# A change to a kernel

A Trainium2 kernel in raw Bass. Each change is traced through the code before it is run; then its result is given, and at the end why.

## The inputs

From the reference program:

~~~python
kernel_name = 'mk_xattn_ffn_d1_seqx_r2_3bedf5'
~~~

The reference program's inputs, by name, type and shape:

~~~text
x: float32 [4, 2048, 512]
ctx_1024: float32 [4, 154, 512]
L0_xattn_Wq: float32 [512, 1024]
L0_xattn_Wkv: float32 [512, 2048]
L0_xattn_Wout: float32 [1024, 512]
L0_xattn_bout: float32 [512]
L0_ffn_w1: float32 [2048, 512]
L0_ffn_b1: float32 [2048]
L0_ffn_w2: float32 [512, 2048]
L0_ffn_b2: float32 [512]
L0_ffn_gamma: float32 [512]
L0_ffn_beta: float32 [512]
~~~

## The kernel

This version passes the check below.

~~~python
import concourse.bass as bass
from concourse import mybir
from contextlib import ExitStack
FP32 = mybir.dt.float32
BF16 = mybir.dt.bfloat16
I16 = mybir.dt.int16
ALU = mybir.AluOpType
ACT = mybir.ActivationFunctionType
AX = mybir.AxisListType
P = 128
B, S, D = 4, 2048, 512
HID = 2048
KV = 154
INNER = 1024
T = B * S // P
KD, KH, KI = D // P, HID // P, INNER // P
HALF = HID // 2
BODY = 8
TURNS = T // BODY
TAIL = KV - P
NB = B * (TAIL + 1)
WELEMS = HID * D
EPS = 1e-5
QMAX = 127.0
OFFSET = 2 ** 14
ROUND = 1.5 * 2 ** 23
MAGIC = ROUND + OFFSET
def block_program(nc, x, ctxT, wvT, wout, bout, w1T, b1, w2T, b2, gamma, beta, out, tail_rows):
    es = ExitStack()
    with es:
        def sb(name, shape, dt=FP32):
            return es.enter_context(nc.sbuf_tensor(name, shape, dt))
        def ps(name, shape, dt=FP32):
            return es.enter_context(nc.psum_tensor(name, shape, dt))
        def sem(name):
            return es.enter_context(nc.semaphore(name))
        w1q = sb("w1q", [P, KD, HID], BF16)
        w2q = sb("w2q", [P, KH, D], BF16)
        gamma_b = sb("gamma_b", [P, D])
        beta_b = sb("beta_b", [P, D])
        b2_b = sb("b2_b", [P, D])
        bout_b = sb("bout_b", [P, D])
        b1_b = sb("b1_b", [P, HID])
        attn = sb("attn", [P, 4 * B, D])
        ident = sb("ident", [P, P], BF16)
        x1 = sb("x1", [P, 8, D])
        xb = sb("xb", [P, 8, D])
        hx = sb("hx", [P, 4, D])
        xqT = sb("xqT", [P, 2, KD, P], BF16)
        hid = sb("hid", [P, 2, HID])
        hround = sb("hround", [P, 2, HID])
        hqT = sb("hqT", [P, 2, KH, P], BF16)
        y = sb("y", [P, 4, D])
        stat6 = sb("stat6", [P, 8, 6])
        mv = sb("mv", [P, 8, 2])
        var_e = sb("var_e", [P, 8])
        rstd = sb("rstd", [P, 8])
        xmax = sb("xmax", [P, 8])
        xstep = sb("xstep", [P, 8])
        xscale = sb("xscale", [P, 8])
        xdeq = sb("xdeq", [P, 8])
        hmax = sb("hmax", [P, 8])
        hstep = sb("hstep", [P, 8])
        hscale = sb("hscale", [P, 8])
        hdeq = sb("hdeq", [P, 8])
        neg_half = sb("neg_half", [P, 1])
        flat = xb[:, 2:8, :].rearrange("p r n -> p (r n)")
        ctx = flat[:, 0:KD * B * KV].rearrange("p (k n) -> p k n", k=KD)
        ctx_tail = flat[:, KD * B * KV:KD * (B * KV + NB)]\
            .rearrange("p (k n) -> p k n", k=KD)
        raw = sb("raw", [P, 2 * KI, D])
        wv_raw, wout_raw = raw[:, 0:KI, :], raw[:, KI:2 * KI, :]
        w2_raw = raw[:, :, :].rearrange("p k n -> p (k n)")
        w1_raw = [hid, hround]
        wvo = hqT[:, :, :, :].rearrange("p a k n -> p (a k n)").bitcast(FP32)\
            .rearrange("p (k n) -> p k n", k=KD)
        tail_out = y[0:NB, 0, :]
        pick_mean = y[0:NB, 1, 0:P]
        wpart = sb("wpart", [P, 2, 16])
        wsum = sb("wsum", [P, 2])
        wmean = sb("wmean", [P, 2])
        wscale = sb("wscale", [P, 2])
        ones = sb("ones", [P, P])
        p_ffn1 = ps("p_ffn1", [P, HID])
        p_hT = ps("p_hT", [P, KH, P], BF16)
        p_xT = ps("p_xT", [P, KD, 2 * P], BF16)
        p_y = ps("p_y", [P, D])
        p_mean = p_xT[:, :, :].rearrange("p k n -> p (k n)").bitcast(FP32)
        p_wsum = p_hT[:, :, :].rearrange("p k n -> p (k n)").bitcast(FP32)
        ins_loaded = [sem(f"ins_loaded{i}") for i in range(KI)]
        ctx_loaded = sem("ctx_loaded")
        w1_loaded = [sem(f"w1_loaded{k}") for k in range(2)]
        w2_loaded = [sem(f"w2_loaded{k}") for k in range(4)]
        vec_loaded = sem("vec_loaded")
        b1_loaded = sem("b1_loaded")
        ones_set, ident_set = sem("ones_set"), sem("ident_set")
        wvo_done, wvo_copied = sem("wvo_done"), sem("wvo_copied")
        ctx_means, tail_gathered = sem("ctx_means"), sem("tail_gathered")
        attn_done, attn_copied = sem("attn_done"), sem("attn_copied")
        mean_done, mean_copied = sem("mean_done"), sem("mean_copied")
        pick_set = sem("pick_set")
        tail_stored = sem("tail_stored")
        attn_spread = [sem(f"attn_spread{b}") for b in range(B)]
        wparts_done = [sem(f"wparts_done{j}") for j in range(2)]
        wsum_done = [sem(f"wsum_done{j}") for j in range(2)]
        wtotal_done = [sem(f"wtotal_done{j}") for j in range(2)]
        wmean_done = [sem(f"wmean_done{j}") for j in range(2)]
        wscale_done = [sem(f"wscale_done{j}") for j in range(2)]
        wround_act = [sem(f"wround_act{j}") for j in range(2)]
        wround_dve = [sem(f"wround_dve{j}") for j in range(2)]
        wq_ready = [sem(f"wq_ready{j}") for j in range(2)]
        x_loaded = [sem(f"x_loaded{r}") for r in range(8)]
        x1_ready, xb_ready = sem("x1_ready"), sem("xb_ready")
        bn_done, stats_ready = sem("bn_done"), sem("stats_ready")
        var_e_done, rstd_ready = sem("var_e_done"), sem("rstd_ready")
        xstd_done, xgamma_done, xnormed = sem("xstd_done"), sem("xgamma_done"), sem("xnormed")
        xmax_done, xstep_done, xscale_ready = sem("xmax_done"), sem("xstep_done"), sem("xscale_ready")
        xdeq_ready, xround_done = sem("xdeq_ready"), sem("xround_done")
        xT_done, xqT_ready = sem("xT_done"), sem("xqT_ready")
        ffn1_done, bias_done, gelu_done = sem("ffn1_done"), sem("bias_done"), sem("gelu_done")
        hmax_done, hstep_done, hscale_ready = sem("hmax_done"), sem("hstep_done"), sem("hscale_ready")
        hdeq_ready, hround_done = sem("hdeq_ready"), sem("hround_done")
        hT_done, hqT_ready = sem("hT_done"), sem("hqT_ready")
        ffn2_done, y_ready = sem("ffn2_done"), sem("y_ready")
        y_stored = [sem(f"y_stored{r}") for r in range(4)]
        def col(t, c):
            return t[:, c % 8:c % 8 + 1]
        def live(i, c, ahead):
            return not isinstance(i, int) or 0 <= BODY * i + c + ahead < T
        def run(eng, step, first=0):
            for c in range(first, BODY):
                step(0, c)
            with eng.Fori(1, TURNS - 1) as i:
                for c in range(BODY):
                    step(i, c)
            for c in range(BODY):
                step(TURNS - 1, c)
            for c in range(3):
                step(TURNS, c)
        def w_piece(j, n):
            return w1_raw[n // 2][:, n % 2, :] if j == 0 else w2_raw[:, n * HID:(n + 1) * HID]
        def wq_piece(j, n):
            return w1q[:, n, :] if j == 0 else w2q[:, 4 * n:4 * n + 4, :].rearrange("p k n -> p (k n)")
        block = es.enter_context(nc.Block())
        @block.sync
        def _(sp):
            def load_x(t):
                sp.dma_start(x1[:, t, :], x[t * P:(t + 1) * P, :]).then_inc(x_loaded[t], 16)
            for k in range(KI):
                sp.dma_start(wv_raw[:, k, :], wvT[k * P:(k + 1) * P, :]).then_inc(ins_loaded[k], 16)
            sp.dma_start(bout_b[:, :], bout.partition_broadcast(P)).then_inc(vec_loaded, 16)
            for k in range(2):
                for h in range(2):
                    sp.dma_start(w1_raw[k][:, h, :], w1T[(2 * k + h) * P:(2 * k + h + 1) * P, :])\
                        .then_inc(w1_loaded[k], 16)
            for v, t in ((gamma_b, gamma), (beta_b, beta), (b2_b, b2)):
                sp.dma_start(v[:, :], t.partition_broadcast(P)).then_inc(vec_loaded, 16)
            for t in range(6):
                load_x(t)
            def load_w2(k):
                sp.dma_start(raw[:, 4 * k:4 * k + 4, :],
                             w2T[k * 4 * P:(k + 1) * 4 * P, :].rearrange("(k p) n -> p k n", p=P))\
                    .then_inc(w2_loaded[k], 16)
            def spread_tail(b):
                mean = tail_rows[B * TAIL + b, :]
                sp.dma_start(attn[0:TAIL, 4 * b + 1, :], tail_rows[b * TAIL:(b + 1) * TAIL, :])\
                    .then_inc(attn_spread[b], 16)
                sp.dma_start(attn[TAIL:P, 4 * b + 1, :], mean.partition_broadcast(P - TAIL))\
                    .then_inc(attn_spread[b], 16)
                for r in ((2, 3) if b else (3,)):
                    sp.dma_start(attn[:, 4 * b + r, :], mean.partition_broadcast(P))\
                        .then_inc(attn_spread[b], 16)
            sp.wait_ge(wvo_done, 4)
            for k in range(4):
                load_w2(k)
            sp.dma_start(b1_b[:, :], b1.partition_broadcast(P)).then_inc(b1_loaded, 16)
            sp.wait_ge(attn_copied, 1)
            sp.dma_start(tail_rows, tail_out).then_inc(tail_stored, 16)
            sp.wait_ge(tail_stored, 16)
            spread_tail(0)
            load_x(6)
            load_x(7)
            for b in range(1, B):
                spread_tail(b)
            def step(i, c):
                s = BODY * i + c
                if live(i, c, 8):
                    sp.wait_ge(xb_ready, s + 1)
                    sp.dma_start(x1[:, c, :], x[bass.ds((s + 8) * P, P), :]).then_inc(x_loaded[c], 16)
                if live(i, c, -3):
                    sp.wait_ge(y_ready, s - 2)
                    sp.dma_start(out[bass.ds((s - 3) * P, P), :], y[:, (c - 3) % 4, :])\
                        .then_inc(y_stored[(c - 3) % 4], 16)
            run(sp, step)
            for r in range(4):
                sp.wait_ge(y_stored[r], 16 * (T // 4))
        @block.gpsimd
        def _(pool):
            pool.memset(ones[:, :], 1.0).then_inc(ones_set, 1)
            pool.memset(neg_half[:, :], -0.5).then_inc(ones_set, 1)
            pool.memset(ident[:, :], 0.0).then_inc(ident_set, 1)
            pool.wait_ge(ident_set, 1)
            pool.affine_select(out=ident[:, :], in_=ident[:, :], compare_op=ALU.not_equal, fill=1.0,
                               base=0, pattern=[[-1, P]], channel_multiplier=1).then_inc(ident_set, 1)
            pool.memset(pick_mean, 0.0).then_inc(pick_set, 1)
            pool.wait_ge(pick_set, 1)
            pool.affine_select(out=pick_mean, in_=pick_mean, compare_op=ALU.not_equal, fill=1.0,
                               base=-(B * TAIL), pattern=[[0, P]], channel_multiplier=1).then_inc(pick_set, 1)
            def add_attention(i, c):
                tok, r = (i, c + 2) if c + 2 < BODY else (i + 1, c + 2 - BODY)
                if isinstance(tok, int):
                    tok = tok % TURNS
                at = 2 * tok + r if r < 2 else 4 * (tok // 2) + 2
                if isinstance(tok, int):
                    a = attn[:, at, :]
                else:
                    a = attn[:, bass.ds(at, 1), :].rearrange("p a n -> p (a n)")
                pool.tensor_tensor(x1[:, c, :], x1[:, c, :], a, ALU.add).then_inc(x1_ready, 1)
            def factor(t, c):
                pool.tensor_scalar(col(var_e, c), mv[:, c % 8, 1:2], 1.0 + EPS, EPS * EPS,
                                   ALU.mult, ALU.add).then_inc(var_e_done, 1)
                pool.wait_ge(var_e_done, t + 1)
                pool.tensor_tensor(col(rstd, c), col(var_e, c), neg_half[:, :], ALU.pow)\
                    .then_inc(rstd_ready, 1)
            def affine(t, c):
                h = hx[:, c % 4, :]
                pool.wait_ge(xstd_done, t + 1)
                pool.tensor_tensor(h, h, gamma_b[:, :], ALU.mult).then_inc(xgamma_done, 1)
                pool.wait_ge(xgamma_done, t + 1)
                pool.tensor_tensor(h, h, beta_b[:, :], ALU.add).then_inc(xnormed, 1)
            def round_h(t, c):
                pool.wait_ge(xscale_ready, t + 1)
                pool.tensor_tensor(col(xdeq, c), col(xstep, c), wmean[:, 0:1], ALU.mult)\
                    .then_inc(xdeq_ready, 1)
                h = hx[:, c % 4, :]
                pool.tensor_scalar(h, h, col(xscale, c), MAGIC, ALU.mult, ALU.add)\
                    .then_inc(xround_done, 1)
            def hidden_deq(t, c):
                pool.tensor_tensor(col(hdeq, c), col(hstep, c), wmean[:, 1:2], ALU.mult)\
                    .then_inc(hdeq_ready, 1)
            def add_b2(t, c, slot_used):
                pool.wait_ge(xstd_done, t + 1)
                if slot_used:
                    pool.wait_ge(y_ready, t - 7)
                pool.tensor_tensor(xb[:, c % 8, :], x1[:, c % 8, :], b2_b[:, :], ALU.add)\
                    .then_inc(xb_ready, 1)
            def first_sum(t):
                pool.wait_ge(x_loaded[t], 16)
                add_attention(0, t)
            def first_factor(t):
                pool.wait_ge(stats_ready, t + 1)
                factor(t, t)
            pool.wait_ge(ones_set, 2)
            pool.wait_ge(mean_copied, 1)
            first_sum(0)
            first_sum(1)
            first_factor(0)
            pool.wait_ge(vec_loaded, 64)
            affine(0, 0)
            first_factor(1)
            pool.wait_ge(wmean_done[0], 1)
            round_h(0, 0)
            first_sum(2)
            first_sum(3)
            round_h(1, 1)
            first_factor(2)
            first_sum(4)
            first_factor(3)
            affine(2, 2)
            round_h(2, 2)
            affine(3, 3)
            first_sum(5)
            round_h(3, 3)
            first_factor(4)
            pool.wait_ge(wmean_done[1], 1)
            pool.wait_ge(hstep_done, 1)
            hidden_deq(0, 0)
            add_b2(0, 0, False)
            affine(4, 4)
            first_sum(6)
            first_factor(5)
            add_b2(1, 1, False)
            pool.wait_ge(attn_copied, 1 + B)
            for b in range(B):
                pool.wait_ge(attn_spread[b], 64 if b else 48)
            round_h(4, 4)
            first_sum(7)
            def step(i, c):
                s = BODY * i + c
                if live(i, c, 1) and live(i, c, -4):
                    round_h(s + 1, c + 1)
                n, r = i + (c + 6) // BODY, (c + 6) % BODY
                if live(i, c, -2) and live(i, c, -3):
                    pool.wait_ge(hstep_done, s - 1)
                if live(i, c, 6):
                    pool.wait_ge(x_loaded[r], 16 * (n + 1))
                if live(i, c, 4):
                    pool.wait_ge(stats_ready, s + 5)
                if live(i, c, -2) and live(i, c, -3):
                    hidden_deq(s - 2, c - 2)
                if live(i, c, 6):
                    add_attention(n, r)
                if live(i, c, 4):
                    factor(s + 4, c + 4)
                if live(i, c, 0):
                    add_b2(s, c, live(i, c, -8))
                if live(i, c, 3):
                    affine(s + 3, c + 3)
            run(pool, step, 2)
        @block.scalar
        def _(act):
            for k in range(KI):
                act.dma_start(wout_raw[:, k, :], wout[k * P:(k + 1) * P, :]).then_inc(ins_loaded[k], 16)
            act.dma_start(ctx[:, :, :], ctxT.rearrange("(k p) n -> p k n", p=P)).then_inc(ctx_loaded, 16)
            for m in range(KD):
                act.wait_ge(wvo_done, m + 1)
                nc.scalar.activation(wvo[:, m, :], p_ffn1[:, m * D:(m + 1) * D], ACT.Copy)\
                    .then_inc(wvo_copied, 1)
            def round_weights(j, n):
                act.wait_ge(wscale_done[j], 1)
                nc.scalar.activation(wq_piece(j, n).bitcast(I16), w_piece(j, n), ACT.Copy,
                                     scale=wscale[:, j:j + 1]).then_inc(wround_act[j], 1)
            def evac_x(t, c):
                act.wait_ge(xT_done, t + 1)
                nc.scalar.activation(xqT[:, c % 2, :, :], p_xT[:, :, 0:P].bitcast(I16),
                                     ACT.Copy, bias=-float(OFFSET)).then_inc(xqT_ready, 1)
            round_weights(0, 0)
            round_weights(0, 1)
            act.wait_ge(mean_done, 1)
            nc.scalar.activation(attn[:, 2, :], p_mean, ACT.Copy).then_inc(mean_copied, 1)
            for n in range(8):
                if n % 2 == 0:
                    act.wait_ge(w2_loaded[n // 2], 16)
                if n >= 1:
                    act.wait_ge(wparts_done[1], n)
                nc.scalar.activation(y[:, 2:4, :], raw[:, 2 * n:2 * n + 2, :], ACT.Abs,
                                     accum_out=wpart[:, 1, n:n + 1]).then_inc(wparts_done[1], 1)
            evac_x(0, 0)
            round_weights(1, 0)
            round_weights(1, 1)
            def gelu(t, c, h):
                act.wait_ge(bias_done, 2 * t + h + 1)
                g = hid[:, c % 2, h * HALF:(h + 1) * HALF]
                nc.scalar.activation(g, g, ACT.Gelu).then_inc(gelu_done, 1)
            gelu(0, 0, 0)
            evac_x(1, 1)
            gelu(0, 0, 1)
            round_weights(1, 3)
            def step(i, c):
                s = BODY * i + c
                if live(i, c, -2):
                    for h in range(2):
                        act.wait_ge(hT_done, 2 * (s - 2) + h + 1)
                        if h == 0 and live(i, c, -4):
                            act.wait_ge(ffn2_done, s - 3)
                        nc.scalar.activation(hqT[:, c % 2, 8 * h:8 * h + 8, :],
                                             p_hT[:, 8 * h:8 * h + 8, :].bitcast(I16),
                                             ACT.Copy, bias=-float(OFFSET)).then_inc(hqT_ready, 1)
                if live(i, c, -1):
                    act.wait_ge(hscale_ready, s)
                    if live(i, c, -3):
                        act.wait_ge(hT_done, 2 * (s - 2))
                    nc.scalar.activation(hround[:, (c - 1) % 2, :], hid[:, (c - 1) % 2, :], ACT.Copy,
                                         scale=col(hscale, c - 1), bias=MAGIC).then_inc(hround_done, 1)
                if live(i, c, 0):
                    gelu(s, c, 0)
                if live(i, c, 1):
                    if live(i, c, -1):
                        act.wait_ge(ffn1_done, 2 * s)
                    evac_x(s + 1, c + 1)
                if live(i, c, 0):
                    gelu(s, c, 1)
            run(act, step, 1)
        @block.vector
        def _(dve):
            dve.wait_ge(ctx_loaded, 16)
            for b in range(B):
                nc.vector.tensor_reduce(ctx_tail[:, :, B * TAIL + b], ctx[:, :, b * KV:(b + 1) * KV], AX.X, ALU.add)\
                    .then_inc(ctx_means, 1)
                nc.vector.tensor_copy(ctx_tail[:, :, b * TAIL:(b + 1) * TAIL],
                                      ctx[:, :, b * KV + P:(b + 1) * KV]).then_inc(tail_gathered, 1)
            dve.wait_ge(ctx_means, B)
            nc.vector.tensor_scalar(ctx_tail[:, :, B * TAIL:NB], ctx_tail[:, :, B * TAIL:NB],
                                    1.0 / KV, None, ALU.mult).then_inc(tail_gathered, 1)
            def mean(j, parts):
                dve.wait_ge(wparts_done[j], parts)
                nc.vector.tensor_reduce(wsum[:, j:j + 1], wpart[:, j, 0:parts], AX.X, ALU.add)\
                    .then_inc(wsum_done[j], 1)
                dve.wait_ge(wtotal_done[j], 1)
                nc.vector.tensor_scalar(wmean[:, j:j + 1], p_wsum[:, j * D:j * D + 1], 1.0 / WELEMS, EPS,
                                        ALU.mult, ALU.max).then_inc(wmean_done[j], 1)
                dve.wait_ge(wmean_done[j], 1)
                nc.vector.reciprocal(wscale[:, j:j + 1], wmean[:, j:j + 1]).then_inc(wscale_done[j], 1)
            def round_weights(j, n):
                dve.wait_ge(wscale_done[j], 1)
                nc.vector.tensor_scalar(wq_piece(j, n).bitcast(I16), w_piece(j, n), wscale[:, j:j + 1], None,
                                        ALU.mult).then_inc(wround_dve[j], 1)
            def clip(j, n):
                nc.vector.tensor_scalar(wq_piece(j, n), wq_piece(j, n).bitcast(I16), -1.0, 1.0, ALU.max, ALU.min)\
                    .then_inc(wq_ready[j], 1)
            for k in range(2):
                dve.wait_ge(w1_loaded[k], 32)
                nc.vector.tensor_reduce(wpart[:, 0, 8 * k:8 * k + 8],
                                        w1_raw[k][:, :, :].rearrange("p h (a n) -> p (h a) n", n=D),
                                        AX.X, ALU.add, apply_absolute_value=True).then_inc(wparts_done[0], 8)
            mean(0, 16)
            round_weights(0, 2)
            round_weights(0, 3)
            dve.wait_ge(wround_dve[0], 1)
            clip(0, 2)
            dve.wait_ge(vec_loaded, 16)
            dve.wait_ge(attn_done, 1)
            nc.vector.tensor_tensor(tail_out, p_y[0:NB, :], bout_b[0:NB, :], ALU.add).then_inc(attn_copied, 1)
            def attn_rows(b):
                dve.wait_ge(attn_done, b + 2)
                nc.vector.tensor_tensor(attn[:, 4 * b, :], p_ffn1[:, b * D:(b + 1) * D], bout_b[:, :], ALU.add)\
                    .then_inc(attn_copied, 1)
            def standardise(t, c):
                nc.vector.tensor_scalar(hx[:, c % 4, :], x1[:, c % 8, :],
                                        mv[:, c % 8, 0:1], col(rstd, c),
                                        ALU.subtract, ALU.mult).then_inc(xstd_done, 1)
            def h_max(t, c):
                dve.wait_ge(xnormed, t + 1)
                nc.vector.tensor_reduce(col(xmax, c), hx[:, c % 4, :], AX.X, ALU.max,
                                        apply_absolute_value=True).then_inc(xmax_done, 1)
            def h_step(t, c):
                dve.wait_ge(xmax_done, t + 1)
                nc.vector.tensor_scalar(col(xstep, c), col(xmax, c), EPS, 1.0 / QMAX,
                                        ALU.max, ALU.mult).then_inc(xstep_done, 1)
            def statistics(t, c):
                dve.wait_ge(x1_ready, t + 1)
                nc.vector.bn_stats(stat6[:, c % 8, :], x1[:, c % 8, :]).then_inc(bn_done, 1)
            def first_stats(t):
                statistics(t, t)
                dve.wait_ge(bn_done, t + 1)
                nc.vector.bn_aggr(mv[:, t, :], stat6[:, t, :]).then_inc(stats_ready, 1)
            def first_standardise(t):
                dve.wait_ge(rstd_ready, t + 1)
                standardise(t, t)
            def first_scale(t):
                h_max(t, t)
                h_step(t, t)
                dve.wait_ge(xstep_done, t + 1)
                nc.vector.reciprocal(col(xscale, t), col(xstep, t)).then_inc(xscale_ready, 1)
            def first_affine(t):
                h = hx[:, t, :]
                dve.wait_ge(xstd_done, t + 1)
                nc.vector.tensor_tensor(h, h, gamma_b[:, :], ALU.mult).then_inc(xgamma_done, 1)
                dve.wait_ge(xgamma_done, t + 1)
                nc.vector.tensor_tensor(h, h, beta_b[:, :], ALU.add).then_inc(xnormed, 1)
            def bias(c, s, h):
                dve.wait_ge(ffn1_done, 2 * s + h + 1)
                nc.vector.scalar_tensor_tensor(hid[:, c % 2, h * HALF:(h + 1) * HALF],
                                               p_ffn1[:, h * HALF:(h + 1) * HALF], col(xdeq, c),
                                               b1_b[:, h * HALF:(h + 1) * HALF], ALU.mult, ALU.add)\
                    .then_inc(bias_done, 1)
            def gelu_max(t, c):
                dve.wait_ge(gelu_done, 2 * (t + 1))
                nc.vector.tensor_reduce(col(hmax, c), hid[:, c % 2, :], AX.X, ALU.max,
                                        apply_absolute_value=True).then_inc(hmax_done, 1)
                dve.wait_ge(hmax_done, t + 1)
                nc.vector.tensor_scalar(col(hstep, c), col(hmax, c), EPS, 1.0 / QMAX,
                                        ALU.max, ALU.mult).then_inc(hstep_done, 1)
                dve.wait_ge(hstep_done, t + 1)
                nc.vector.reciprocal(col(hscale, c), col(hstep, c)).then_inc(hscale_ready, 1)
            dve.wait_ge(wround_dve[0], 2)
            clip(0, 3)
            for n in range(2):
                dve.wait_ge(wround_act[0], n + 1)
                clip(0, n)
            attn_rows(0)
            first_stats(0)
            first_stats(1)
            first_standardise(0)
            attn_rows(1)
            first_scale(0)
            first_standardise(1)
            first_affine(1)
            mean(1, 8)
            first_scale(1)
            first_stats(2)
            attn_rows(2)
            attn_rows(3)
            first_stats(3)
            first_standardise(2)
            dve.wait_ge(b1_loaded, 16)
            dve.wait_ge(xdeq_ready, 1)
            bias(0, 0, 0)
            first_standardise(3)
            bias(0, 0, 1)
            first_scale(2)
            gelu_max(0, 0)
            dve.wait_ge(xdeq_ready, 2)
            bias(1, 1, 0)
            bias(1, 1, 1)
            first_scale(3)
            first_stats(4)
            round_weights(1, 2)
            for n in range(2):
                dve.wait_ge(wround_act[1], n + 1)
                clip(1, n)
            dve.wait_ge(wround_act[1], 3)
            clip(1, 3)
            dve.wait_ge(wround_dve[1], 1)
            clip(1, 2)
            dve.wait_ge(xT_done, 1)
            first_standardise(4)
            gelu_max(1, 1)
            first_stats(5)
            dve.wait_ge(xdeq_ready, 3)
            dve.wait_ge(hround_done, 1)
            bias(2, 2, 0)
            bias(2, 2, 1)
            first_scale(4)
            dve.wait_ge(xT_done, 2)
            first_standardise(5)
            first_stats(6)
            first_stats(7)
            def step(i, c):
                s = BODY * i + c
                if live(i, c, 3):
                    dve.wait_ge(rstd_ready, s + 4)
                    if live(i, c, -1):
                        dve.wait_ge(xT_done, s)
                    standardise(s + 3, c + 3)
                if live(i, c, -3):
                    dve.wait_ge(ffn2_done, s - 2)
                    dve.wait_ge(hdeq_ready, s - 2)
                    dve.wait_ge(xb_ready, s - 2)
                    if live(i, c, -7):
                        dve.wait_ge(y_stored[(c - 3) % 4], 16 * (2 * i + (c - 3) // 4))
                    nc.vector.scalar_tensor_tensor(y[:, (c - 3) % 4, :], p_y[:, :], col(hdeq, c - 3),
                                                   xb[:, (c - 3) % 8, :], ALU.mult, ALU.add)\
                        .then_inc(y_ready, 1)
                if live(i, c, -1):
                    gelu_max(s - 1, c - 1)
                if live(i, c, 0):
                    dve.wait_ge(xdeq_ready, s + 1)
                    if live(i, c, -2):
                        dve.wait_ge(hround_done, s - 1)
                    bias(c, s, 0)
                if live(i, c, 2):
                    h_max(s + 2, c + 2)
                if live(i, c, 5):
                    statistics(s + 5, c + 5)
                if live(i, c, 2):
                    h_step(s + 2, c + 2)
                if live(i, c, 0):
                    bias(c, s, 1)
                if live(i, c, 2):
                    dve.wait_ge(xstep_done, s + 3)
                    if live(i, c, 5):
                        dve.wait_ge(bn_done, s + 6)
                    nc.vector.reciprocal(col(xscale, c + 2), col(xstep, c + 2)).then_inc(xscale_ready, 1)
                if live(i, c, 5):
                    nc.vector.bn_aggr(mv[:, (c + 5) % 8, :], stat6[:, (c + 5) % 8, :]).then_inc(stats_ready, 1)
            run(dve, step, 3)
        @block.tensor
        def _(pe):
            def transpose_h(t, c):
                pe.wait_ge(xround_done, t + 1)
                low = hx[:, c % 4, :].bitcast(BF16).rearrange("p (n two) -> p n two", two=2)[:, :, 0]
                for k in range(KD):
                    tr = nc.tensor.transpose(p_xT[:, k, 0:P], low[:, k * P:(k + 1) * P], ident[:, :])
                tr.then_inc(xT_done, 1)
            for k in range(KI):
                pe.wait_ge(ins_loaded[k], 32)
                for m in range(KD):
                    mm = nc.tensor.matmul(p_ffn1[:, m * D:(m + 1) * D], wv_raw[:, k, m * P:(m + 1) * P],
                                          wout_raw[:, k, :], start=(k == 0), stop=(k == KI - 1))
                    if k == KI - 1:
                        mm.then_inc(wvo_done, 1)
            pe.wait_ge(ones_set, 1)
            pe.wait_ge(wsum_done[0], 1)
            nc.tensor.matmul(p_wsum[:, 0:1], ones[:, :], wsum[:, 0:1], start=True, stop=True)\
                .then_inc(wtotal_done[0], 1)
            pe.wait_ge(tail_gathered, B + 1)
            for k in range(KD):
                pe.wait_ge(wvo_copied, k + 1)
                mm = nc.tensor.matmul(p_y[0:NB, :], ctx_tail[:, k, :], wvo[:, k, :],
                                      start=(k == 0), stop=(k == KD - 1))
            mm.then_inc(attn_done, 1)
            for b in range(B):
                for k in range(KD):
                    mm = nc.tensor.matmul(p_ffn1[:, b * D:(b + 1) * D], ctx[:, k, b * KV:b * KV + P],
                                          wvo[:, k, :], start=(k == 0), stop=(k == KD - 1))
                    if b == 0 and k == 1:
                        pe.wait_ge(pick_set, 2)
                        pe.wait_ge(attn_copied, 1)
                        nc.tensor.matmul(p_mean, pick_mean, tail_out, start=True, stop=True)\
                            .then_inc(mean_done, 1)
                    if b == B - 1 and k == 1:
                        pe.wait_ge(ident_set, 2)
                        transpose_h(0, 0)
                        pe.wait_ge(wsum_done[1], 1)
                        nc.tensor.matmul(p_wsum[:, D:D + 1], ones[:, :], wsum[:, 1:2], start=True, stop=True)\
                            .then_inc(wtotal_done[1], 1)
                mm.then_inc(attn_done, 1)
            def step(i, c):
                s = BODY * i + c
                if live(i, c, -2):
                    pe.wait_ge(hround_done, s - 1)
                    if not live(i, c, -3):
                        pe.wait_ge(wmean_done[1], 1)
                    else:
                        pe.wait_ge(hqT_ready, 2 * (s - 2))
                    low = hround[:, c % 2, :].bitcast(BF16).rearrange("p (n two) -> p n two", two=2)[:, :, 0]
                    for k in range(KH):
                        tr = nc.tensor.transpose(p_hT[:, k, :], low[:, k * P:(k + 1) * P], ident[:, :])
                        if k % 8 == 7:
                            tr.then_inc(hT_done, 1)
                if live(i, c, 0):
                    if not live(i, c, -1):
                        pe.wait_ge(wq_ready[0], KD)
                    pe.wait_ge(xqT_ready, s + 1)
                    for n in range(4):
                        if not live(i, c, -1):
                            pe.wait_ge(attn_copied, 2 + n)
                        if n % 2 == 0 and live(i, c, -1):
                            pe.wait_ge(bias_done, 2 * (s - 1) + n // 2 + 1)
                        for k in range(KD):
                            mm = nc.tensor.matmul(p_ffn1[:, n * D:(n + 1) * D], xqT[:, c % 2, k, :],
                                                  w1q[:, k, n * D:(n + 1) * D], start=(k == 0), stop=(k == KD - 1))
                        if n % 2 == 1:
                            mm.then_inc(ffn1_done, 1)
                if live(i, c, 1):
                    pe.wait_ge(xqT_ready, s + 1)
                    transpose_h(s + 1, c + 1)
                if live(i, c, -2):
                    if not live(i, c, -3):
                        pe.wait_ge(wq_ready[1], 4)
                    else:
                        pe.wait_ge(y_ready, s - 2)
                    for k in range(KH):
                        if k % 8 == 0:
                            pe.wait_ge(hqT_ready, 2 * (s - 2) + k // 8 + 1)
                        mm = nc.tensor.matmul(p_y[:, :], hqT[:, c % 2, k, :], w2q[:, k, :],
                                              start=(k == 0), stop=(k == KH - 1))
                    mm.then_inc(ffn2_done, 1)
            run(pe, step)
def kernel(x, ctx_1024, L0_xattn_Wq, L0_xattn_Wkv, L0_xattn_Wout, L0_xattn_bout,
           L0_ffn_w1, L0_ffn_b1, L0_ffn_w2, L0_ffn_b2, L0_ffn_gamma, L0_ffn_beta):
    import numpy as np
    import concourse.bacc as bacc
    from concourse.bass_utils import run_bass_kernel_spmd
    f = np.ascontiguousarray
    ctx = np.asarray(ctx_1024)
    arrays = {
        "x": f(np.roll(np.asarray(x).reshape(B * S, D), -2 * P, axis=0)),
        "ctxT": f(ctx.reshape(B * KV, D).T),
        "wvT": f(np.asarray(L0_xattn_Wkv)[:, INNER:].T),
        "wout": f(np.asarray(L0_xattn_Wout)),
        "bout": f(np.asarray(L0_xattn_bout)),
        "w1T": f(np.asarray(L0_ffn_w1).T),
        "b1": f(np.asarray(L0_ffn_b1)),
        "w2T": f(np.asarray(L0_ffn_w2).T),
        "b2": f(np.asarray(L0_ffn_b2)),
        "gamma": f(np.asarray(L0_ffn_gamma)),
        "beta": f(np.asarray(L0_ffn_beta)),
    }
    nc = bacc.Bacc("TRN2", target_bir_lowering=False, num_devices=1)
    args = {n: nc.dram_tensor(n, a.shape, mybir.dt.from_np(a.dtype), kind="ExternalInput").ap()
            for n, a in arrays.items()}
    out = nc.dram_tensor("out", (B * S, D), FP32, kind="ExternalOutput").ap()
    tail_rows = nc.dram_tensor("tail_rows", (NB, D), FP32, kind="Internal").ap()
    block_program(nc, out=out, tail_rows=tail_rows, **args)
    r = run_bass_kernel_spmd(nc, [arrays], core_ids=[0])
    return np.roll(np.asarray(r.results[0]["out"]), 2 * P, axis=0).reshape(B, S, D)
~~~

## The check

Each version is built for the chip and then run in the instruction-level simulator with its race detector on. The run must end, and the outputs must be finite and agree with the reference within bounds. A version can fail by a data race, a semaphore race, a deadlock, NaN or inf, wrong values, a read of memory that it has not written, or a refusal by the build. The simulator fills memory that was never written with NaN and refuses most reads of bytes that still belong to an earlier tile.

## Change 1, to the kernel above

~~~diff
--- before.py
+++ after.py
@@ -46,6 +46,8 @@
         x1 = sb("x1", [P, 8, D])
         xb = sb("xb", [P, 8, D])
         hx = sb("hx", [P, 4, D])
+        xint = sb("xint", [P, D], I16)
+        xq = sb("xq", [P, 2, D], BF16)
         xqT = sb("xqT", [P, 2, KD, P], BF16)
         hid = sb("hid", [P, 2, HID])
         hround = sb("hround", [P, 2, HID])
@@ -80,7 +82,7 @@
         wsum = sb("wsum", [P, 2])
         wmean = sb("wmean", [P, 2])
         wscale = sb("wscale", [P, 2])
-        ones = sb("ones", [P, P])
+        ones = y[:, 1, P:2 * P]
         p_ffn1 = ps("p_ffn1", [P, HID])
         p_hT = ps("p_hT", [P, KH, P], BF16)
         p_xT = ps("p_xT", [P, KD, 2 * P], BF16)
@@ -116,7 +118,8 @@
         xstd_done, xgamma_done, xnormed = sem("xstd_done"), sem("xgamma_done"), sem("xnormed")
         xmax_done, xstep_done, xscale_ready = sem("xmax_done"), sem("xstep_done"), sem("xscale_ready")
         xdeq_ready, xround_done = sem("xdeq_ready"), sem("xround_done")
-        xT_done, xqT_ready = sem("xT_done"), sem("xqT_ready")
+        xq_ready = sem("xq_ready")
+        xqT_loaded = [sem(f"xqT_loaded{r}") for r in range(2)]
         ffn1_done, bias_done, gelu_done = sem("ffn1_done"), sem("bias_done"), sem("gelu_done")
         hmax_done, hstep_done, hscale_ready = sem("hmax_done"), sem("hstep_done"), sem("hscale_ready")
         hdeq_ready, hround_done = sem("hdeq_ready"), sem("hround_done")
@@ -125,6 +128,8 @@
         y_stored = [sem(f"y_stored{r}") for r in range(4)]
         def col(t, c):
             return t[:, c % 8:c % 8 + 1]
+        def halves(i, c):
+            return 16 * (4 * i + c // 2 + 1)
         def live(i, c, ahead):
             return not isinstance(i, int) or 0 <= BODY * i + c + ahead < T
         def run(eng, step, first=0):
@@ -182,21 +187,29 @@
             load_x(7)
             for b in range(1, B):
                 spread_tail(b)
+            def transpose_x(t, c):
+                sp.wait_ge(xq_ready, t + 1)
+                sp.dma_start_transpose(xqT[:, c % 2, :, :], xq[:, c % 2, :]).then_inc(xqT_loaded[c % 2], 16)
+            for t in range(2):
+                transpose_x(t, t)
             def step(i, c):
                 s = BODY * i + c
-                if live(i, c, 8):
-                    sp.wait_ge(xb_ready, s + 1)
-                    sp.dma_start(x1[:, c, :], x[bass.ds((s + 8) * P, P), :]).then_inc(x_loaded[c], 16)
+                if live(i, c, 1) and live(i, c, -1):
+                    sp.wait_ge(ffn1_done, 2 * s)
+                    transpose_x(s + 1, c + 1)
                 if live(i, c, -3):
                     sp.wait_ge(y_ready, s - 2)
                     sp.dma_start(out[bass.ds((s - 3) * P, P), :], y[:, (c - 3) % 4, :])\
                         .then_inc(y_stored[(c - 3) % 4], 16)
+                if live(i, c, 8):
+                    sp.wait_ge(xb_ready, s + 1)
+                    sp.dma_start(x1[:, c, :], x[bass.ds((s + 8) * P, P), :]).then_inc(x_loaded[c], 16)
             run(sp, step)
             for r in range(4):
                 sp.wait_ge(y_stored[r], 16 * (T // 4))
         @block.gpsimd
         def _(pool):
-            pool.memset(ones[:, :], 1.0).then_inc(ones_set, 1)
+            pool.memset(ones, 1.0).then_inc(ones_set, 1)
             pool.memset(neg_half[:, :], -0.5).then_inc(ones_set, 1)
             pool.memset(ident[:, :], 0.0).then_inc(ident_set, 1)
             pool.wait_ge(ident_set, 1)
@@ -228,13 +241,15 @@
                 pool.tensor_tensor(h, h, gamma_b[:, :], ALU.mult).then_inc(xgamma_done, 1)
                 pool.wait_ge(xgamma_done, t + 1)
                 pool.tensor_tensor(h, h, beta_b[:, :], ALU.add).then_inc(xnormed, 1)
-            def round_h(t, c):
+            def narrow_x(i, c):
+                t = BODY * i + c
                 pool.wait_ge(xscale_ready, t + 1)
                 pool.tensor_tensor(col(xdeq, c), col(xstep, c), wmean[:, 0:1], ALU.mult)\
                     .then_inc(xdeq_ready, 1)
-                h = hx[:, c % 4, :]
-                pool.tensor_scalar(h, h, col(xscale, c), MAGIC, ALU.mult, ALU.add)\
-                    .then_inc(xround_done, 1)
+                pool.wait_ge(xround_done, t + 1)
+                if live(i, c, -2):
+                    pool.wait_ge(xqT_loaded[c % 2], halves(i, c - 2))
+                pool.tensor_copy(xq[:, c % 2, :], xint[:, :]).then_inc(xq_ready, 1)
             def hidden_deq(t, c):
                 pool.tensor_tensor(col(hdeq, c), col(hstep, c), wmean[:, 1:2], ALU.mult)\
                     .then_inc(hdeq_ready, 1)
@@ -259,18 +274,18 @@
             affine(0, 0)
             first_factor(1)
             pool.wait_ge(wmean_done[0], 1)
-            round_h(0, 0)
+            narrow_x(0, 0)
             first_sum(2)
             first_sum(3)
-            round_h(1, 1)
+            narrow_x(0, 1)
             first_factor(2)
             first_sum(4)
             first_factor(3)
             affine(2, 2)
-            round_h(2, 2)
+            narrow_x(0, 2)
             affine(3, 3)
             first_sum(5)
-            round_h(3, 3)
+            narrow_x(0, 3)
             first_factor(4)
             pool.wait_ge(wmean_done[1], 1)
             pool.wait_ge(hstep_done, 1)
@@ -283,12 +298,12 @@
             pool.wait_ge(attn_copied, 1 + B)
             for b in range(B):
                 pool.wait_ge(attn_spread[b], 64 if b else 48)
-            round_h(4, 4)
+            narrow_x(0, 4)
             first_sum(7)
             def step(i, c):
                 s = BODY * i + c
                 if live(i, c, 1) and live(i, c, -4):
-                    round_h(s + 1, c + 1)
+                    narrow_x(i, c + 1)
                 n, r = i + (c + 6) // BODY, (c + 6) % BODY
                 if live(i, c, -2) and live(i, c, -3):
                     pool.wait_ge(hstep_done, s - 1)
@@ -320,10 +335,13 @@
                 act.wait_ge(wscale_done[j], 1)
                 nc.scalar.activation(wq_piece(j, n).bitcast(I16), w_piece(j, n), ACT.Copy,
                                      scale=wscale[:, j:j + 1]).then_inc(wround_act[j], 1)
-            def evac_x(t, c):
-                act.wait_ge(xT_done, t + 1)
-                nc.scalar.activation(xqT[:, c % 2, :, :], p_xT[:, :, 0:P].bitcast(I16),
-                                     ACT.Copy, bias=-float(OFFSET)).then_inc(xqT_ready, 1)
+            def round_x(i, c):
+                t = BODY * i + c
+                act.wait_ge(xscale_ready, t + 1)
+                if live(i, c, -1):
+                    act.wait_ge(xq_ready, t)
+                nc.scalar.activation(xint[:, :], hx[:, c % 4, :], ACT.Copy,
+                                     scale=col(xscale, c)).then_inc(xround_done, 1)
             round_weights(0, 0)
             round_weights(0, 1)
             act.wait_ge(mean_done, 1)
@@ -335,7 +353,7 @@
                     act.wait_ge(wparts_done[1], n)
                 nc.scalar.activation(y[:, 2:4, :], raw[:, 2 * n:2 * n + 2, :], ACT.Abs,
                                      accum_out=wpart[:, 1, n:n + 1]).then_inc(wparts_done[1], 1)
-            evac_x(0, 0)
+            round_x(0, 0)
             round_weights(1, 0)
             round_weights(1, 1)
             def gelu(t, c, h):
@@ -343,8 +361,9 @@
                 g = hid[:, c % 2, h * HALF:(h + 1) * HALF]
                 nc.scalar.activation(g, g, ACT.Gelu).then_inc(gelu_done, 1)
             gelu(0, 0, 0)
-            evac_x(1, 1)
+            round_x(0, 1)
             gelu(0, 0, 1)
+            round_x(0, 2)
             round_weights(1, 3)
             def step(i, c):
                 s = BODY * i + c
@@ -364,12 +383,10 @@
                                          scale=col(hscale, c - 1), bias=MAGIC).then_inc(hround_done, 1)
                 if live(i, c, 0):
                     gelu(s, c, 0)
-                if live(i, c, 1):
-                    if live(i, c, -1):
-                        act.wait_ge(ffn1_done, 2 * s)
-                    evac_x(s + 1, c + 1)
                 if live(i, c, 0):
                     gelu(s, c, 1)
+                if live(i, c, 2):
+                    round_x(i, c + 2)
             run(act, step, 1)
         @block.vector
         def _(dve):
@@ -503,7 +520,7 @@
             clip(1, 3)
             dve.wait_ge(wround_dve[1], 1)
             clip(1, 2)
-            dve.wait_ge(xT_done, 1)
+            dve.wait_ge(xround_done, 1)
             first_standardise(4)
             gelu_max(1, 1)
             first_stats(5)
@@ -512,7 +529,7 @@
             bias(2, 2, 0)
             bias(2, 2, 1)
             first_scale(4)
-            dve.wait_ge(xT_done, 2)
+            dve.wait_ge(xround_done, 2)
             first_standardise(5)
             first_stats(6)
             first_stats(7)
@@ -521,7 +538,7 @@
                 if live(i, c, 3):
                     dve.wait_ge(rstd_ready, s + 4)
                     if live(i, c, -1):
-                        dve.wait_ge(xT_done, s)
+                        dve.wait_ge(xround_done, s)
                     standardise(s + 3, c + 3)
                 if live(i, c, -3):
                     dve.wait_ge(ffn2_done, s - 2)
@@ -557,12 +574,6 @@
             run(dve, step, 3)
         @block.tensor
         def _(pe):
-            def transpose_h(t, c):
-                pe.wait_ge(xround_done, t + 1)
-                low = hx[:, c % 4, :].bitcast(BF16).rearrange("p (n two) -> p n two", two=2)[:, :, 0]
-                for k in range(KD):
-                    tr = nc.tensor.transpose(p_xT[:, k, 0:P], low[:, k * P:(k + 1) * P], ident[:, :])
-                tr.then_inc(xT_done, 1)
             for k in range(KI):
                 pe.wait_ge(ins_loaded[k], 32)
                 for m in range(KD):
@@ -572,7 +583,7 @@
                         mm.then_inc(wvo_done, 1)
             pe.wait_ge(ones_set, 1)
             pe.wait_ge(wsum_done[0], 1)
-            nc.tensor.matmul(p_wsum[:, 0:1], ones[:, :], wsum[:, 0:1], start=True, stop=True)\
+            nc.tensor.matmul(p_wsum[:, 0:1], ones, wsum[:, 0:1], start=True, stop=True)\
                 .then_inc(wtotal_done[0], 1)
             pe.wait_ge(tail_gathered, B + 1)
             for k in range(KD):
@@ -590,10 +601,8 @@
                         nc.tensor.matmul(p_mean, pick_mean, tail_out, start=True, stop=True)\
                             .then_inc(mean_done, 1)
                     if b == B - 1 and k == 1:
-                        pe.wait_ge(ident_set, 2)
-                        transpose_h(0, 0)
                         pe.wait_ge(wsum_done[1], 1)
-                        nc.tensor.matmul(p_wsum[:, D:D + 1], ones[:, :], wsum[:, 1:2], start=True, stop=True)\
+                        nc.tensor.matmul(p_wsum[:, D:D + 1], ones, wsum[:, 1:2], start=True, stop=True)\
                             .then_inc(wtotal_done[1], 1)
                 mm.then_inc(attn_done, 1)
             def step(i, c):
@@ -602,6 +611,7 @@
                     pe.wait_ge(hround_done, s - 1)
                     if not live(i, c, -3):
                         pe.wait_ge(wmean_done[1], 1)
+                        pe.wait_ge(ident_set, 2)
                     else:
                         pe.wait_ge(hqT_ready, 2 * (s - 2))
                     low = hround[:, c % 2, :].bitcast(BF16).rearrange("p (n two) -> p n two", two=2)[:, :, 0]
@@ -612,7 +622,7 @@
                 if live(i, c, 0):
                     if not live(i, c, -1):
                         pe.wait_ge(wq_ready[0], KD)
-                    pe.wait_ge(xqT_ready, s + 1)
+                    pe.wait_ge(xqT_loaded[c % 2], halves(i, c))
                     for n in range(4):
                         if not live(i, c, -1):
                             pe.wait_ge(attn_copied, 2 + n)
@@ -623,9 +633,6 @@
                                                   w1q[:, k, n * D:(n + 1) * D], start=(k == 0), stop=(k == KD - 1))
                         if n % 2 == 1:
                             mm.then_inc(ffn1_done, 1)
-                if live(i, c, 1):
-                    pe.wait_ge(xqT_ready, s + 1)
-                    transpose_h(s + 1, c + 1)
                 if live(i, c, -2):
                     if not live(i, c, -3):
                         pe.wait_ge(wq_ready[1], 4)
~~~

### Trace

1. The hunks, in order:
- SBUF gains `xint` [P, D] I16 and `xq` [P, 2, D] BF16.
- `ones` becomes `y[:, 1, P:2 * P]`.
- `xT_done` and `xqT_ready` go; `xq_ready` and `xqT_loaded[0..1]` come in.
- `halves(i, c)` is added.
- The sync queue gains `transpose_x`: two calls before the loop and one per step. The x1 load moves to the end of the step.
- Pool: the `ones` memset uses the view; `round_h` becomes `narrow_x`, which waits for `xround_done`, then copies `xint` to `xq`.
- Scalar: `evac_x` becomes `round_x`, which writes `xint` and increments `xround_done`. Calls for tiles 0, 1 and 2 stand in the prologue, and `round_x(i, c + 2)` in the step.
- Vector: waits on `xT_done` become waits on `xround_done` with the same counts.
- Tensor: `transpose_h` and its calls go. The ident wait moves, and FFN1 waits for `xqT_loaded`.

2. Space, in bytes per partition. Old tensors:
- w1q and w2q 32768; gamma, beta, b2 and bout 8192; b1_b 8192; attn 32768; ident 256
- x1 and xb 32768; hx 8192; xqT 2048; hid and hround 32768; hqT 8192; y 8192
- stat6, mv, ten columns and neg_half 580; raw 32768; wpart and the three pairs 152; ones 512

The sum is 208348. The new sum is 208348 - 512 + 1024 + 2048 = 210908. The Trainium skill's SBUF page gives 224 - 16 = 208 KiB, which is 212992. About 2 KiB remain, enough for padding of the few small tensors. It fits.

3. Does `ones` in y collide with anything? `pick_mean` holds columns 0:128 of row 1 and `ones` columns 128:256. `tail_out` is row 0, and the Abs output is `y[:, 2:4, :]`. The first y result in row 1 is tile 1, at vector step 4. The last read of `ones` is the `wtotal_done[1]` matmul, and vector passes `dve.wait_ge(wtotal_done[j], 1)` inside `mean(1, 8)` well before that. Closed.

4. The DMA transpose: source xq slot [128, 512] bf16, destination [128, 4, 128] bf16 in SBUF, issued from sync. The Trainium skill's DMA page asks for HWDGE, an SBUF destination, a 2-byte dtype and partitions in multiples of 16; all hold. Every transpose comes from sync, so there is one transposing stream. The builder's reading of the 3-D destination is not printed.

5. Counts of `halves`. Tile t = 8i + c is number t//2 + 1 of its parity.
- i=0, c=0: 16.
- Tile 8 from `narrow_x(0, 8)`: the wait is `halves(0, 6)` = 64, four even tiles 0, 2, 4, 6. Correct.
- c=0, i=3: `halves(3, -2)` = 16*12, tiles 0..22 even, which are 12. Correct.
- Tile 63: `halves(7, 7)` = 16*32. Correct.

Can two transposes share one semaphore in flight? Transpose t+2 waits for `xq_ready` of t+3, and that `narrow_x` waited for `xqT_loaded` of tile t. No overlap.

6. Buffer reuse.
- xqT: transpose t waits for `ffn1_done` 2(t-1), tiles up to t-2, the former slot user.
- xint: `round_x` waits for `xq_ready` t, so the copy of tile t-1 has read it.
- hx: `standardise(s + 3)` overwrites tile s-1 after `xround_done` s. For tiles 4 and 5 the waits are 1 and 2.

The reuse is ordered.

7. Steady state. Scalar step s ends in `round_x` of s+2, which needs `xscale_ready` from vector step s and `xq_ready` of tile s+1 from pool step s. Pool step s opens with `narrow_x` of s+1, needing scalar step s-1. Vector step s needs `xnormed` of tile s+2 from pool step s-1, `xdeq_ready` of tile s from pool step s-1, and FFN1 of tile s. FFN1 needs the transpose at sync step s-1, which needs `xq_ready` of tile s (pool step s-1) and `ffn1_done` of tile s-2. Each edge goes to an earlier step or to an earlier place in the same step. No cycle for, say, s = 20.

8. The prologue has its own order, so it is traced apart. Pool after `wmean_done[0]`: `narrow_x(0, 0)`, `first_sum(2)`, `first_sum(3)`, `narrow_x(0, 1)`, `first_factor(2)`.
Scalar: eight Abs passes, `round_x(0, 0)`, `round_weights(1, 0)`, `round_weights(1, 1)`, `gelu(0, 0, 0)`, `round_x(0, 1)`.
Tile 0: vector `first_scale(0)` raises `xscale_ready` to 1, scalar raises `xround_done` to 1, and pool copies and raises `xq_ready` to 1. Then sums 2 and 3 bring `x1_ready` to 4. Vector meanwhile does `mean(1, 8)` with PE (PE reaches that matmul at b=3, k=1), which releases `round_weights(1, ...)`, then `first_scale(1)`, giving `xscale_ready` 2, and the statistics of tiles 2 and 3 with `attn_rows(2)` and `attn_rows(3)` between.

9. Question: who releases pool from `narrow_x(0, 1)`? It now holds `pool.wait_ge(xround_done, t + 1)` with t=1, value 2. The second increment is scalar's `round_x(0, 1)`, queued behind `gelu(0, 0, 0)`.
That gelu has `act.wait_ge(bias_done, 2 * t + h + 1)`, value 1. Only `bias` increments `bias_done`, and its first call, `bias(0, 0, 0)`, stands in the vector stream after `first_standardise(2)`.
`first_standardise(2)` has `dve.wait_ge(rstd_ready, t + 1)`, value 3. Only `factor` increments `rstd_ready`, and the third call is pool's `first_factor(2)`, just after `narrow_x(0, 1)`.

10. The ring is: pool at `xround_done` >= 2 with value 1; scalar at `bias_done` >= 1 with value 0; vector at `rstd_ready` >= 3 with value 2. Could another increment break it? `xround_done` has the single site in `round_x`, and the calls for tiles 0, 1, 2 are in stream order. Scalar cannot step past its own wait. `first_factor(0)` and `first_factor(1)` give exactly 2. No escape.
Before the change, `round_h(1, 1)` waited only for `xscale_ready` 2, which vector supplies before `first_standardise(2)`, so the ring did not exist.

11. Remaining engines: sync issues transpose 0, then waits in `transpose_x(1, 1)` for `xq_ready` 2, also from the stuck `narrow_x(0, 1)`. PE can run FFN1 of tile 0 from `xqT_loaded[0]` 16, but it increments only `ffn1_done`, which none of the three stuck waits reads. PE then stops for tile 1.

12. Weighing: space, aliasing, counts and reuse close. The ring among pool, scalar and vector in the prologue follows from program order alone, on every schedule, before any output tile. A build refusal of the transpose's operand form could come sooner, and no printed rule supports one. The forecast is a deadlock.

Verdict before the run: it deadlocks (chance of passing: 2 in 100).

### Result

The version deadlocked.

~~~text
DeadlockException: Deadlock detected!
simulate(): machine quiescent with 16 timeline(s) still parked — deadlock:
  core 0 I-103: parked on SemWait { wait: SyncWait { sync_type: semaphore, id: 171, ant_name: Some("xq_ready"), wait_mode: sem_ge_imm, wait_value: Some(2), wait_reg: None }, receive_overhead_ns: 0 }
  core 0 I-1055: parked on SemWait { wait: SyncWait { sync_type: semaphore, id: 175, ant_name: Some("bias_done"), wait_mode: sem_ge_imm, wait_value: Some(1), wait_reg: None }, receive_overhead_ns: 8 }
  core 0 I-1593: parked on SemWait { wait: SyncWait { sync_type: semaphore, id: 162, ant_name: Some("rstd_ready"), wait_mode: sem_ge_imm, wait_value: Some(3), wait_reg: None }, receive_overhead_ns: 7 }
  core 0 I-2478: parked on SemWait { wait: SyncWait { sync_type: semaphore, id: 173, ant_name: Some("xqT_loaded1"), wait_mode: sem_ge_imm, wait_value: Some(16), wait_reg: None }, receive_overhead_ns: 12 }
  core 0 I-456: parked on SemWait { wait: SyncWait { sync_type: semaphore, id: 170, ant_name: Some("xround_done"), wait_mode: sem_ge_imm, wait_value: Some(2), wait_reg: None }, receive_overhead_ns: 35 }
[cut]
~~~

## Trying a fix

Steps 8 to 10 of the trace found this ring. I-456 is the wait in `narrow_x(0, 1)` for `xround_done` 2, I-1055 the `bias_done` 1 wait of `gelu(0, 0, 0)`, and I-1593 the `rstd_ready` 3 wait of `first_standardise(2)`. `round_x(0, 1)` must precede that gelu.

~~~diff
--- before.py
+++ after.py
@@ -361,6 +361,6 @@
                 g = hid[:, c % 2, h * HALF:(h + 1) * HALF]
                 nc.scalar.activation(g, g, ACT.Gelu).then_inc(gelu_done, 1)
+            round_x(0, 1)
             gelu(0, 0, 0)
-            round_x(0, 1)
             gelu(0, 0, 1)
             round_x(0, 2)
~~~

`round_x(0, 1)` now needs only `xscale_ready` 2 and `xq_ready` 1, both supplied before `bias(0, 0, 0)`. Later, `round_x(0, 2)` needs `first_scale(2)`, and `round_x(0, 3)` follows the gelus of tile 1, whose biases precede `first_standardise(4)`, so no second ring appears. Counts and space do not change. The risk left is what the deadlock hid: the element order of the transpose into `xqT`, or a race in the steady loop. Chance of passing: 87 in 100.

The patched version passed the check.

The passing run confirms that the moved `round_x(0, 1)` breaks the ring and that no second fault hid behind it in the check; the patched version was not run on a chip. The patch cures the fault. It adds no wait: `gelu(0, 0, 0)` only stands behind one more scalar call, and the rest of the change stays. Directly after `round_weights(1, 0)`, the call would need the same two counts.

## Why change 1 failed

The rule comes from the code: queues run in program order, so a wait can never end when its only supplier stands behind a wait that itself needs something queued after the first one. Before the change, the pool rounded tile 1 itself in `round_h(1, 1)` and needed nothing that scalar had queued behind `gelu(0, 0, 0)`: it waited for `xscale_ready` 2, and the scalar work behind that count, such as the Abs passes that `mean(1, 8)` reads, stands ahead of the gelu. A chip would hang too: the Trainium skill's page on debugging hangs names unsatisfiable semaphore waits as a cause. Not run on a chip.

The trace in hindsight. Steps 9 and 10 decided it, and they hold: they name the three waits and their values. Step 11's two followers, sync and PE, were found parked as well.

Step 4 left the builder's reading of the transpose destination open. The failing run reached the simulator, so the build did not refuse it, and the patched version passed with that transpose in place. Steps 3 and 5 to 7 closed aliasing, counts, reuse and the steady loop, and the patched version ran to its end with the same lines there.

To carry over. When a change makes one engine wait for work newly placed on another engine's queue, walk the hand-ordered prologue apart from the steady loop. For each new wait, list what stands ahead of its increment on the supplier's queue, and follow those waits back to see whether they need something behind the new wait.
